# A change to a kernel

A Trainium2 kernel in raw Bass. Each change is traced through the code before it is run; then its result is given, and at the end why.

## The inputs

From the reference program:

~~~python
kernel_name = 'mk_vit_tower_d1_tok_img4096_r4_020dea'
~~~

The reference program's inputs, by name, type and shape:

~~~text
x: float32 [32, 64, 64, 2]
L0_tok_A_abslog: float32 [64, 64]
L0_tok_A_phase: float32 [64, 64]
L0_attn_wq: float32 [1024, 1024]
L0_attn_wk: float32 [1024, 1024]
L0_attn_wv: float32 [1024, 1024]
L0_attn_wo: float32 [1024, 1024]
L0_ffn_qweight: int32 [8, 1024, 32]
L0_ffn_lut4: float32 [1024, 16]
L0_ffn_lut8: float32 [1024, 256]
L0_ffn_bias: float32 [1024]
~~~

## The kernel

This version passes the check below. Parts that the changes do not touch are left out, as marked.

~~~python
from contextlib import ExitStack
import numpy as np
import concourse.bass as bass
import concourse.mybir as mybir
F32, F16, I32, U16 = mybir.dt.float32, mybir.dt.float16, mybir.dt.int32, mybir.dt.uint16
ALU, ACT, AX = mybir.AluOpType, mybir.ActivationFunctionType, mybir.AxisListType
P = 128
IMAGES, T, N = 32, 64, 64
L = 1024
TOKENS = IMAGES * T
TILES = TOKENS // P
IMGS = P // T
HEADS, HD = 32, 32
KT = L // P
HALF = 512
L1, L2, L3, L4 = 4, 256, 16, 16
HC = 4
STAGES = 4
CHUNKS = T // HC
PIECES = 4 * KT
# ... lines 21 to 27 left out
J = 74
# ... lines 29 to 33 left out
LUT = 16
# ... lines 35 to 37 left out
TERMS = LUT - 1
def shape_constants():
# ... lines 40 to 45 left out
    m = np.concatenate([16.0 * np.arange(L3), np.arange(L4), 256.0 * np.arange(L1), [1.0]])
    mults = np.broadcast_to(m, (P, JM)).astype(np.float32)
# ... lines 48 to 53 left out
def build(nc, a, out):
    ctx = ExitStack()
    with ctx:
# ... lines 57 to 60 left out
        h0_dram = nc.dram_tensor("h0_scratch", (L1, IMAGES, T, L2), F32, kind="Internal").ap()
        h1_dram = nc.dram_tensor("h1_scratch", (TILES, P, L), F32, kind="Internal").ap()
        wf_dram = nc.dram_tensor("wf_scratch", (P, 4 * 2, DQ_STEPS, P), F16, kind="Internal").ap()
        h0_rows = h0_dram.rearrange("a c h l -> a (c h) l").rearrange("a (n p) l -> n p a l", p=P)
        weights = sb("weights", [P, PIECES, 2, L], F16)
# ... lines 66 to 90 left out
        A = carver()
        w_stage = A(F32, STAGES, L)
        table = A(F32, T, J)
        abslog, phase = A(F32, T), A(F32, T)
        gr, gi, g_t1, g_t2, g_t3 = (A(F32, T) for _ in range(5))
        gp1, gp2, gp_t = (A(F32, T, L1) for _ in range(3))
        mults_s = A(F32, JM)
# ... lines 98 to 104 stand in the diff
        B = carver()
        scores = B(F32, 2, CH, T)
        o_n = B(F32, L)
        o_t = B(F16, 2, KT, P)
        p_t = B(F16, 2, CH, P)
        h_in = B(F32, L)
        x_t = B(F16, 2, KT, P)
        q_t, k_t = B(F16, 2, KT, P), B(F16, 2, KT, P)
# ... lines 113 to 118 left out
        dq_lut = B(F32, LUT)
        dq_w = B(F32, HALF)
        dq_term = B(F32, 2, HALF)
        dq_idx = B(U16, HALF)
        dq_mask = B(U16, 4, HALF)
        dq_planes = dq_mask[:, 3].bitcast(I32).rearrange("p (w a) -> p w a", w=WORDS)
# ... lines 125 to 135 left out
        xc_t = C(F16, 2, 2, KT, P)
        xn = C(F32, 2, L)
        wf = weights[:, 0:KT, :, :].rearrange("p k s o -> p (k s o)").rearrange("p (k s t o) -> p k s t o", k=4, s=2, t=DQ_STEPS)
        banks = [ctx.enter_context(nc.psum_tensor(f"bank{i}", [P, HALF], F32)) for i in range(8)]
# ... lines 140 to 146 stand in the diff
            "v_pe v_hi_ready v_lo_ready s_pe s_masked s_max s_sub s_exp pt_pe pt_hi pt_lo av_pe av_inv o_ready "
            "ot_pe ot_hi ot_lo wo_pe h1_ready res_loaded h1_stored zeros_ready "
            "dq_loaded lut_loaded lut_ready dq_step dqt_pe dqt_hi dqt_lo dq_stored "
            "wf_loaded wf_last_loaded eps_b eps_c carrier_ready bias_loaded hc_loaded_0 hc_loaded_1 hc_loaded_2 hc_loaded_3 cln_step cvar_ready crstd_ready cxn_ready cb_ready cxt_pe cxt_hi cxt_lo f_pe f_out out_stored_0 out_stored_1 out_stored_2 out_stored_3").split()}
# ... lines 151 to 161 left out
        def col(name):
            s, n = COLS[name]
            return slice(s, s + n)
        @block.sync
        def _(sp):
            for dst, name in ((abslog, "abslog_t"), (phase, "phase_t"), (mults_s, "c_mults")):
                sp.dma_start(dst, a[name]).then_inc(S["ab_loaded"], 16)
            for dst, name in ((ident[:], "c_ident"), (rot_c[:], "c_rot"), (mask[:], "c_mask"), (shifts[:], "c_shifts")):
                sp.dma_start(dst, a[name]).then_inc(S["const_loaded"], 16)
            def load_piece(m, slot, first=False):
                if not first:
                    sp.wait_ge(S["w_lo"], m - STAGES + 1)
                sp.dma_start(w_stage[:, slot], a["w_t"][m]).then_inc(S[f"w_loaded_{slot}"], 16)
            def load_pieces(m0, m1):
# ... lines 176 to 199 stand in the diff
            four_chunks(CHUNKS // STAGES - 1, last=True)
            for par in range(2):
                sp.wait_ge(S[f"h0_stored_{par}"], 16 * CHUNKS // 2)
            def load_h(t):
                sp.dma_start(h_in.rearrange("p (a l) -> p a l", a=L1), h0_rows[t]).then_inc(S["h_loaded"], 16)
# ... lines 205 to 212 left out
            def turn(t, more, more_ln):
# ... lines 214 to 216 left out
                if not (isinstance(t, int) and t == 0):
                    sp.wait_ge(S["dq_sum"], TERMS * t)
                sp.dma_start(dq_words, a["qwords"][t]).then_inc(S["dq_loaded"], 16)
                sp.dma_start(dq_lut, a["lut4_steps"][t]).then_inc(S["lut_loaded"], 16)
# ... lines 221 to 226 left out
                sp.dma_start(h_res.rearrange("p (a l) -> p a l", a=L1), h0_rows[t]).then_inc(S["res_loaded"], 16)
# ... lines 228 to 239 left out
            def prefetch_c():
                sp.wait_ge(S["v_pe"], 2 * TILES)
                sp.wait_ge(S["q_stacked"], 16 * 12 * TILES)
                sp.wait_ge(S["k_stacked"], 16 * 12 * TILES)
# ... lines 244 to 248 left out
                sp.wait_ge(S["av_pe"], NCH * TILES)
# ... lines 250 to 253 left out
            load_pieces(CHUNKS + STAGES, 3 * KT + KT // 2)
            stack(q_t, q3, (0, 1, 0), 0, S["q_stacked"], S["qt_hi"], S["qt_lo"])
            load_pieces(3 * KT + KT // 2, PIECES)
            stack(k_t, k3, (0, 0, 1), 0, S["k_stacked"], S["kt_hi"], S["kt_lo"])
            turn(0, True, True)
            with sp.Fori(1, TILES - 2) as t:
                turn(t, True, True)
            turn(TILES - 2, True, False)
            turn(TILES - 1, False, False)
            sp.wait_ge(S["h1_stored"], 16 * TILES)
# ... lines 264 to 278 left out
            for slot in range(SLOTS):
                sp.wait_ge(S[f"out_stored_{slot}"], 16 * TILES // SLOTS)
        @block.tensor
        def _(pe):
            def mix(g, par, first=False):
# ... lines 284 to 288 left out
                for h in range(HC):
                    o = banks[2 * par + h // 2][:, (h % 2) * L2:(h % 2 + 1) * L2]
                    nc.tensor.matmul(o, w_pow[:, par, h], q1_pow[:, par, h], start=True, stop=False)
                    last = nc.tensor.matmul(o, w_pow[:, par, h], q2_pow[:, par, h], start=False, stop=True)
                    if h % 2:
                        last.then_inc(S["mixed"], 1)
# ... lines 295 to 299 left out
            def transpose8(src, b0, b1, done):
                for k in range(KT):
                    last = nc.tensor.transpose((b0 if k < 4 else b1)[:, (k % 4) * P:(k % 4 + 1) * P],
                                               src[:, k * P:(k + 1) * P], ident[:])
                    if k % 4 == 3:
                        last.then_inc(done, 1)
            def product(bank, x, w, half, done, part=(0, KT)):
                for k in range(*part):
                    for n, (xp, wp) in enumerate(((0, 0), (0, 1), (1, 0))):
                        last = nc.tensor.matmul(bank[:, :], x[:, xp, k], w(k, wp, half), start=(k == 0 and n == 0),
                                                stop=(k == KT - 1 and n == 2))
                if part[1] == KT:
                    last.then_inc(done, 1)
            def w_of(mat):
                return lambda k, part, half: weights[:, mat * KT + k, part, half * HALF:(half + 1) * HALF]
            FRONT, BACK = (0, KT // 2), (KT // 2, KT)
# ... lines 316 to 320 left out
            def weight_transposes(t):
                pe.wait_ge(S["dq_sum"], TERMS * (t + 1))
                for k in range(4):
                    last = nc.tensor.transpose(out_bank[:, k * P:(k + 1) * P], dq_w[:, k * P:(k + 1) * P], ident[:])
                last.then_inc(S["dqt_pe"], 1)
            def body(t, att, qkv, ln):
                u = t + 1
                if qkv:
                    pe.wait_ge(S["xt_lo"], 2 * u + 2)
                    if att and not (isinstance(t, int) and t == 0):
# ... lines 331 to 335 left out
                def score_chunk(c):
                    for b in range(2):
                        if c:
                            pe.wait_ge(S["s_masked"], 16 * t + 4 * c - 2 + 2 * b)
                        for h in range(4):
                            head = c * CH + b * 4 + h
                            last = nc.tensor.matmul(M[b][:, h * P:(h + 1) * P], q3[0:96, head], k3[0:96, head],
                                                    start=True, stop=True)
                        last.then_inc(S["s_pe"], 1)
                def prob_transposes(c):
                    pe.wait_ge(S["s_exp"], 8 * t + 2 * c + 2)
                    for b in range(2):
                        if c:
                            pe.wait_ge(S["pt_lo"], 8 * t + 2 * c - 1 + b)
                        for h in range(4):
                            last = nc.tensor.transpose(M[2 + b][:, h * P:(h + 1) * P], probs[:, c % 2, b * 4 + h], ident[:])
                        last.then_inc(S["pt_pe"], 1)
                def values_chunk(c):
# ... lines 354 to 358 left out
                    for h in range(CH):
# ... lines 360 to 363 left out
                        last = nc.tensor.matmul(o, p_t[:, 1, h], v_hi[:, head], start=False, stop=True)
                    last.then_inc(S["av_pe"], 1)
                if att:
                    if not (isinstance(t, int) and t == 0):
                        pe.wait_ge(S["ot_lo"], 2 * t)
                    score_chunk(0)
                if qkv:
                    product(G[0], x_t, Q, 0, S["q_pe"], BACK)
                if att:
                    score_chunk(1)
                if qkv:
# ... lines 375 to 381 stand in the diff
                    product(G[1], x_t, Q, 1, S["q_pe"], BACK)
                    product(G[2], x_t, K, 0, S["k_pe"], FRONT)
                if att:
# ... lines 385 to 391 stand in the diff
                    if att:
                        pe.wait_ge(S["s_masked"], 16 * t + 16)
                    transpose8(rot, M[0], M[1], S["qt_pe"])
                    product(G[0], x_t, K, 1, S["k_pe"], FRONT)
                if att:
                    values_chunk(1)
                    prob_transposes(2)
                if qkv:
                    product(G[0], x_t, K, 1, S["k_pe"], BACK)
                    if not att:
                        pe.wait_ge(S["w_lo"], 3 * KT)
                    product(G[1], x_t, V, 0, S["v_pe"], FRONT)
                if att:
                    values_chunk(2)
                    prob_transposes(3)
                if qkv:
# ... lines 408 to 410 left out
                if qkv:
# ... lines 412 to 416 left out
                if att and not qkv:
# ... lines 418 to 420 left out
                if att:
                    pe.wait_ge(S["o_ready"], 4 * t + 4)
                    if qkv:
                        pe.wait_ge(S["qt_lo"], 2 * u + 2)
                    transpose8(o_n, M[0], M[1], S["ot_pe"])
                if qkv:
# ... lines 427 to 429 left out
                if att:
                    if isinstance(t, int) and t == 0:
                        pe.wait_ge(S["w_lo"], PIECES)
                    pe.wait_ge(S["ot_lo"], 2 * t + 2)
                    if qkv:
                        pe.wait_ge(S["v_lo_ready"], 2 * u + 1)
                    product(G[0], o_t, O, 0, S["wo_pe"])
                    if qkv:
                        weight_transposes(t)
                    product(G[1], o_t, O, 1, S["wo_pe"])
                    if not qkv:
                        weight_transposes(t)
            pe.wait_ge(S["xn_ready"], 1)
            pe.wait_ge(S["h0_copied"], 2 * CHUNKS)
            transpose8(h_in, M[2], M[3], S["xt_pe"])
            pe.wait_ge(S["xt_lo"], 2)
            pe.wait_ge(S["w_lo"], 2 * KT)
# ... lines 447 to 449 left out
            with pe.Fori(1, TILES - 2) as t:
                body(t, True, True, True)
            body(TILES - 2, True, True, False)
            body(TILES - 1, True, False, False)
# ... lines 454 to 460 left out
            def pair(g, first=False, last=False):
                for par in range(2):
# ... lines 463 to 466 left out
                    elif par:
                        pe.wait_ge(S["h1_ready"], 2 * TILES)
# ... lines 469 to 480 left out
        def _(act):
            act.wait_ge(S["logs_ready"], 1)
            nc.scalar.activation(powers, powers, ACT.Exp).then_inc(S["powers_ready"], 1)
            re, im, both = slice(0, N), slice(N, P), slice(0, P)
            def sine(name, rows, m, sign):
                nc.scalar.activation(table[rows, :, col(name)], turns[rows, :, m], ACT.Sin,
                                     scale=sign * UNDER_TWO_PI).then_inc(S["table_sin"], 1)
            def cosine(name, rows, m, sign):
                bias_at = half_pi[rows, 0:1] if sign > 0 else half_pi[rows, 1:2]
                nc.scalar.activation(table[rows, :, col(name)], turns_abs[rows, :, m], ACT.Sin, bias=bias_at,
                                     scale=-sign * UNDER_TWO_PI).then_inc(S["table_sin"], 1)
            act.wait_ge(S["turns_ready"], 1)
# ... lines 493 to 497 left out
            act.wait_ge(S["turns_ready"], 2)
# ... lines 499 to 506 left out
            def piece_hi(g, slot):
                act.wait_ge(S[f"w_loaded_{slot}"], 16 * (g + 1))
                nc.scalar.activation(weights[:, STAGES * g + slot, 0], w_stage[:, slot], ACT.Copy, scale=WS).then_inc(S["w_hi"], 1)
            def pieces_hi(m0, m1):
                for g in range(m0 // STAGES, m1 // STAGES):
                    for slot in range(STAGES):
                        piece_hi(g, slot)
            def four_chunks(g, first=False):
                for k in range(STAGES):
                    n, par = STAGES * g + k, k % 2
                    if k < STAGES - 1:
                        piece_hi(g, k + 1)
                    else:
                        piece_hi(g + 1, 0)
                    for b in range(2):
                        act.wait_ge(S["mixed"], 2 * n + b + 1)
                        if first and k < 2:
                            if b == 0:
                                act.wait_ge(S["table_ready"], 3)
                                act.wait_ge(S["x_ready"], 1)
                        else:
                            act.wait_ge(S[f"h0_stored_{par}"], 16 * (2 * g + k // 2))
                        nc.scalar.activation(h0_stage[:, par, 2 * b:2 * b + 2].rearrange("p h l -> p (h l)"),
                                             banks[2 * par + b][:, :], ACT.Copy).then_inc(S["h0_copied"], 1)
            piece_hi(0, 0)
            four_chunks(0, True)
            with act.Fori(1, CHUNKS // STAGES) as g:
                four_chunks(g)
# ... lines 535 to 547 left out
            def body(t, att, qkv, ln):
# ... lines 549 to 559 left out
                def p_hi(c):
                    for b in range(2):
                        act.wait_ge(S["pt_pe"], 8 * t + 2 * c + b + 1)
                        if b == 0:
                            act.wait_ge(S["av_pe"], 4 * t + c)
                        nc.scalar.activation(p_t[:, 0, 4 * b:4 * b + 4].rearrange("p k t -> p (k t)"), M[2 + b][:, :],
                                             ACT.Copy, scale=PS).then_inc(S["pt_hi"], 1)
                def dq_terms(v0, v1):
                    if v0 == 0:
                        act.wait_ge(S["lut_loaded"], 16 * t + 16)
                    for v in range(v0, v1):
                        act.wait_ge(S["dq_masked"], LUT * t + v + 1)
                        if v and not (isinstance(t, int) and TERMS * t + v <= 2):
                            act.wait_ge(S["dq_sum"], TERMS * t + max(v - 2, 0))
                        nc.scalar.activation(dq_term[:, v % 2] if v else dq_w, dq_mask[:, v % 4], ACT.Copy,
                                             scale=dq_lut[:, v:v + 1]).then_inc(S["dq_termed"], 1)
                def dq_hi():
                    act.wait_ge(S["dqt_pe"], t + 1)
                    act.wait_ge(S["dq_stored"], 16 * t)
                    nc.scalar.activation(dq_t[:, :, 0], out_bank[:, :].rearrange("p (k o) -> p k o", k=4), ACT.Copy,
# ... lines 580 to 587 stand in the diff
                    dq_terms(2, 4)
                    exps(3)
                    p_hi(2)
                    dq_terms(4, 6)
                    p_hi(3)
                    hi8(xc_t[:, 0], M[2], M[3], S["cxt_pe"], S["cxt_hi"], 0, XS)
# ... lines 594 to 600 stand in the diff
                    exps(0)
                if qkv:
                    act.wait_ge(S["kt_pe"], 2 * u)
                    if att:
                        act.wait_ge(S["h1_stored"], 16 * t)
                    scale_half(u, 0, G[0], S["q_pe"], S["q_scaled"])
                if att:
                    p_hi(0)
                    exps(1)
                    dq_terms(0, 2)
                if qkv:
                    scale_half(u, 1, G[1], S["q_pe"], S["q_scaled"])
                if att:
                    p_hi(1)
                    dq_terms(2, 4)
                    exps(2)
                    exps(3)
                    dq_terms(4, 6)
                if qkv:
                    act.wait_ge(S["q_stacked"], 16 * 12 * u)
                    hi8(q_t, M[0], M[1], S["qt_pe"], S["qt_hi"], 2 * u, 1.0)
                    if not att:
                        pieces_hi(3 * KT, 3 * KT + KT // 2)
                    scale_half(u, 0, G[2], S["k_pe"], S["k_scaled"])
                if att:
                    dq_terms(6, 8)
                    p_hi(2)
                if qkv:
                    scale_half(u, 1, G[0], S["k_pe"], S["k_scaled"])
                if att:
                    p_hi(3)
                    dq_terms(8, 12)
                if qkv:
# ... lines 634 to 640 stand in the diff
                    dq_terms(12, 14)
                    act.wait_ge(S["wo_pe"], 2 * t)
                    hi8(o_t, M[0], M[1], S["ot_pe"], S["ot_hi"], 2 * t, 1.0)
                    dq_terms(14, 16)
                if qkv:
# ... lines 646 to 649 left out
                    dq_hi()
            act.wait_ge(S["const_loaded"], 64)
            hi8(x_t, M[2], M[3], S["xt_pe"], S["xt_hi"], 0, XS)
            for m in range(2 * KT + 1, 3 * KT):
# ... lines 654 to 659 stand in the diff
            body(TILES - 2, True, True, False)
            body(TILES - 1, True, False, False)
            def c_turn(t, par):
                act.wait_ge(S["f_pe"], 2 * t - 2) if not (isinstance(t, int) and t < 2) else None
                hi8(xc_t[:, par], M[0], M[1], S["cxt_pe"], S["cxt_hi"], 2 * t, XS)
            c_turn(1, 1)
            with act.Fori(1, TILES // 2) as g:
# ... lines 667 to 669 left out
        def _(dve):
            V = nc.vector
            st = Step(dve, S["table_step"])
# ... lines 673 to 678 left out
            dve.wait_ge(S["ab_loaded"], 48)
            ph_k, u_turn = g_t1, g_t2
            st.link(V.tensor_scalar(ph_k, phase, 1.0 / TWO_PI, MAGIC, ALU.mult, ALU.add))
            st.link(V.tensor_scalar(ph_k, ph_k, MAGIC, None, ALU.subtract))
            st.link(V.scalar_tensor_tensor(phase, ph_k, -TWO_PI, phase, ALU.mult, ALU.add))
            st.link(V.tensor_scalar(u_turn, phase, 1.0 / TWO_PI, None, ALU.mult))
            full = [P, T, JM]
            st.link(V.tensor_tensor(turns, u_turn.unsqueeze(2).broadcast_to(full), mults_s.unsqueeze(1).broadcast_to(full), ALU.mult))
            st.link(V.tensor_scalar(turns_abs, turns, MAGIC, MAGIC, ALU.add, ALU.subtract))
            V.tensor_tensor(turns, turns, turns_abs, ALU.subtract).then_inc(S["turns_ready"], 1)
            dve.wait_ge(S["turns_ready"], 1)
            V.scalar_tensor_tensor(turns_abs, turns, -1.0, turns, ALU.mult, ALU.max).then_inc(S["turns_ready"], 1)
            st.link(V.tensor_tensor(g_t1, abslog, abslog, ALU.mult))
            st.link(V.tensor_tensor(g_t3, phase, phase, ALU.mult))
            st.link(V.tensor_tensor(g_t1, g_t1, g_t3, ALU.add))
            st.link(V.reciprocal(g_t1, g_t1))
            def times_powers(first, n, m):
                shape = [P, T, 2, n]
                v = table[:, :, first:first + 2 * n].rearrange("p t (two n) -> p t two n", two=2)
                V.tensor_tensor(v, v, powers[:, :, m].unsqueeze(2).broadcast_to(shape), ALU.mult).then_inc(S["table_ready"], 1)
            dve.wait_ge(S["powers_ready"], 1)
            dve.wait_ge(S["table_sin"], 8)
            times_powers(COLS["ar"][0], 1, AC)
            times_powers(COLS["p1"][0], L1, PC)
            ar, ai = table[:, :, col("ar")], table[:, :, col("ai")]
            a3 = lambda x: x.unsqueeze(2)
            dve.wait_ge(S["table_ready"], 2)
            st.link(V.tensor_scalar(ar, ar, 1.0, None, ALU.subtract))
            V.tensor_tensor(a3(gr), ar, a3(abslog), ALU.mult).then_inc(S["table_step"], 1)
            V.tensor_tensor(a3(g_t2), ai, a3(phase), ALU.mult).then_inc(S["table_step"], 1)
            V.tensor_tensor(a3(gi), ai, a3(abslog), ALU.mult).then_inc(S["table_step"], 1)
            st.n += 3
            st.link(V.tensor_tensor(a3(g_t3), ar, a3(phase), ALU.mult))
            V.tensor_tensor(gr, gr, g_t2, ALU.add).then_inc(S["table_step"], 1)
            st.n += 1
            st.link(V.tensor_tensor(gi, gi, g_t3, ALU.subtract))
            V.scalar_tensor_tensor(gr, gr, 2.0, g_t1, ALU.mult, ALU.mult).then_inc(S["table_step"], 1)
            st.n += 1
            st.link(V.scalar_tensor_tensor(gi, gi, 2.0, g_t1, ALU.mult, ALU.mult))
            s4 = [P, T, L1]
            p1, p2 = table[:, :, col("p1")], table[:, :, col("p2")]
            gr4, gi4 = a3(gr).broadcast_to(s4), a3(gi).broadcast_to(s4)
            st.link(V.tensor_tensor(gp1, p1, gr4, ALU.mult))
            st.link(V.tensor_tensor(gp_t, p2, gi4, ALU.mult))
            st.link(V.tensor_tensor(gp1, gp1, gp_t, ALU.add))
            st.link(V.tensor_tensor(gp2, p2, gr4, ALU.mult))
            st.link(V.tensor_tensor(gp_t, p1, gi4, ALU.mult))
            V.tensor_tensor(gp2, gp2, gp_t, ALU.subtract).then_inc(S["gp_ready"], 1)
            dve.wait_ge(S["table_sin"], 13)
            times_powers(COLS["y1"][0], L4, YC)
            dve.wait_ge(S["gp_ready"], 1)
            dve.wait_ge(S["table_ready"], 3)
            dve.wait_ge(S["x_ready"], 1)
            def piece_lo(m, slot):
                dve.wait_ge(S["w_hi"], m + 1)
                V.scalar_tensor_tensor(weights[:, m, 1], w_stage[:, slot], WS, weights[:, m, 0], ALU.mult,
                                       ALU.subtract).then_inc(S["w_lo"], 1)
            def pieces_lo(m0, m1):
                for m in range(m0, m1):
                    piece_lo(m, m % STAGES)
            def four_chunks(g, first=False):
                for k in range(STAGES):
                    n, par = STAGES * g + k, k % 2
                    hs = bass.ds(n * HC, HC)
# ... lines 743 to 751 stand in the diff
                                    table[:, hs, col("y1")].unsqueeze(2).broadcast_to(sq), ALU.mult).then_inc(S["q1_ready"], 1)
                    dve.wait_ge(S["wt_mult"], n + 1)
                    dve.wait_ge(S["w_mult"], n + 1)
                    V.tensor_tensor(w_pow[:, par], w_pow[:, par], w_tmp[:, par], ALU.add).then_inc(S["w_ready"], 1)
                    piece_lo(n, k)
            four_chunks(0, True)
            with dve.Fori(1, CHUNKS // STAGES) as g:
                four_chunks(g)
            def lo8(dst, b0, b1, ready, done, count, scale):
                for b, bank in enumerate((b0, b1)):
                    dve.wait_ge(ready, count + b + 1)
                    V.scalar_tensor_tensor(dst[:, 1, 4 * b:4 * b + 4].rearrange("p k t -> p (k t)"), bank[:, :], scale,
                                           dst[:, 0, 4 * b:4 * b + 4].rearrange("p k t -> p (k t)"), ALU.mult,
# ... lines 765 to 773 left out
            def norm_b(t):
                dve.wait_ge(S["rstd_ready"], t + 1)
                V.tensor_scalar(h_in, h_in, mv[:, 0:1], rstd[:, 1:2], ALU.subtract, ALU.mult).then_inc(S["xn_ready"], 1)
            def rotate_half(u, half, bank, ready, done):
# ... lines 778 to 780 left out
                V.scalar_tensor_tensor(o[:, 0], b[:, 1], rot_c[:, 2:3], o[:, 0], ALU.mult, ALU.add).then_inc(done, 1)
                V.scalar_tensor_tensor(o[:, 1], b[:, 0], rot_c[:, 1:2], o[:, 1], ALU.mult, ALU.add).then_inc(done, 1)
            def values_half(u, half, bank):
                dve.wait_ge(S["v_hi_ready"], 2 * u + half + 1)
                hs = slice(16 * half, 16 * half + 16)
                V.scalar_tensor_tensor(v_lo[:, hs, 0:HD], bank[:, :].rearrange("p (h d) -> p h d", d=HD), XS / (XS * WS),
                                       v_hi[:, hs, 0:HD], ALU.mult, ALU.subtract).then_inc(S["v_lo_ready"], 1)
            def stats_c(t, g, slot):
                norm_stats(hc[:, slot], statc, mvc, t, (S[f"hc_loaded_{slot}"], 16 * g + 16), S["cln_step"], S["cvar_ready"])
            def norm_c(t, slot, first=False):
                if not first:
                    dve.wait_ge(S["cxt_pe"], 2 * t - 2)
                dve.wait_ge(S["crstd_ready"], t + 1)
                V.tensor_scalar(xn[:, slot % 2], hc[:, slot], mvc[:, 0:1], rstdc[:, 1:2], ALU.subtract,
                                ALU.mult).then_inc(S["cxn_ready"], 1)
            def bias_c(t, slot):
                dve.wait_ge(S["cxn_ready"], t + 1)
                V.tensor_tensor(hc[:, slot], hc[:, slot], bias, ALU.add).then_inc(S["cb_ready"], 1)
            DQ = PLANES + 7
            def body(t, att, qkv, ln):
                u = t + 1
                dq = Step(dve, S["dq_step"], DQ, t)
                def masked(c):
                    for b in range(2):
                        dve.wait_ge(S["s_pe"], 8 * t + 2 * c + b + 1)
                        if b == 0:
                            dve.wait_ge(S["s_exp"], 8 * t + 2 * c - 2 if c >= 2 else 8 * t)
                        for i in range(IMGS):
                            r = slice(i * T, i * T + T)
                            src = M[b][r, :].rearrange("p (h s) -> p h s", h=4)[:, :, i * T:i * T + T]
                            V.tensor_tensor(scores[r, c % 2, 4 * b:4 * b + 4], src, mask[r, :].unsqueeze(1).broadcast_to([T, 4, T]),
                                            ALU.add).then_inc(S["s_masked"], 1)
                    dve.wait_ge(S["s_masked"], 16 * t + 4 * c + 4)
                    V.reduce_max(mx[:, c % 2], scores[:, c % 2], AX.X).then_inc(S["s_max"], 1)
                def p_lo(c):
                    for b in range(2):
                        dve.wait_ge(S["pt_hi"], 8 * t + 2 * c + b + 1)
                        V.scalar_tensor_tensor(p_t[:, 1, 4 * b:4 * b + 4].rearrange("p k t -> p (k t)"), M[2 + b][:, :], PS,
                                               p_t[:, 0, 4 * b:4 * b + 4].rearrange("p k t -> p (k t)"), ALU.mult,
                                               ALU.subtract).then_inc(S["pt_lo"], 1)
                def normalise(c):
                    dve.wait_ge(S["av_pe"], 4 * t + c + 1)
                    o = out_bank[:, 0:CH * VW].rearrange("p (h d) -> p h d", d=VW)
                    V.reciprocal(inv.unsqueeze(2), o[:, :, HD:VW]).then_inc(S["av_inv"], 1)
# ... lines 825 to 827 left out
                    V.tensor_tensor(o_n[:, c * CH * HD:(c + 1) * CH * HD].rearrange("p (h d) -> p h d", d=HD), o[:, :, 0:HD],
                                    inv.unsqueeze(2).broadcast_to([P, CH, HD]), ALU.mult).then_inc(S["o_ready"], 1)
                def dq_index():
                    dve.wait_ge(S["dq_loaded"], 16 * t + 16)
                    dve.wait_ge(S["dqt_pe"], t)
                    dve.wait_ge(S["dq_termed"], LUT * t)
                    d4 = dq_planes.rearrange("p w (a k) -> p w a k", a=PLANES)
                    s4 = [P, WORDS, 4]
                    for pl in range(PLANES):
                        V.tensor_tensor(d4[:, :, pl], dq_words[:, pl].unsqueeze(2).broadcast_to(s4),
                                        shifts[:, 4 * pl:4 * pl + 4].unsqueeze(1).broadcast_to(s4),
# ... lines 839 to 842 left out
                def dq_nibbles():
                    full = [P, WORDS, PLANES * 4]
                    dq.link(V.tensor_tensor(dq_planes, dq_planes, shifts[:, 16:32].unsqueeze(1).broadcast_to(full),
# ... lines 846 to 850 left out
                    codes = dq_w.bitcast(I32)
                    dq.link(V.tensor_tensor(codes.rearrange("p (w m k) -> p w m k", m=8, k=4),
                                            d4[:, :, 0].unsqueeze(2).broadcast_to(full),
                                            shifts[:, 32:40].unsqueeze(1).unsqueeze(3).broadcast_to(full),
# ... lines 855 to 865 stand in the diff
                                           ALU.mult, ALU.subtract).then_inc(S["dqt_lo"], 1)
                def residual(half):
                    dve.wait_ge(S["wo_pe"], 2 * t + half + 1)
                    r = h_res[:, half * HALF:(half + 1) * HALF]
# ... lines 870 to 881 stand in the diff
                    stats_c(0, 0, 0)
                    normalise(1)
                    dq_masks(4, 8)
                    p_lo(2)
                    norm_c(0, 0, first=True)
                    normalise(2)
# ... lines 888 to 896 stand in the diff
                    residual(0)
                    residual(1)
                    dq_lo()
                    return
                if att:
                    masked(0)
                    dq_index()
                    masked(1)
                if qkv:
                    rotate_half(u, 0, G[0], S["q_scaled"], S["q_rotated"])
                if att:
                    dq_nibbles()
                    dq_masks(0, 4)
                    p_lo(0)
                    masked(2)
                if qkv:
                    rotate_half(u, 1, G[1], S["q_scaled"], S["q_rotated"])
                if att:
                    normalise(0)
                    masked(3)
                    p_lo(1)
                if ln:
                    norm_stats_b(t + 2)
                if att:
                    dq_masks(4, 8)
                if qkv:
                    lo8(q_t, M[0], M[1], S["qt_hi"], S["qt_lo"], 2 * u, 1.0)
                    if not att:
                        pieces_lo(3 * KT, 3 * KT + KT // 2)
                    rotate_half(u, 0, G[2], S["k_scaled"], S["k_rotated"])
                if att:
                    normalise(1)
                    p_lo(2)
                if ln:
                    norm_b(t + 2)
                if att:
                    dq_masks(8, 12)
                if qkv:
                    rotate_half(u, 1, G[0], S["k_scaled"], S["k_rotated"])
                if att:
                    normalise(2)
                    p_lo(3)
                    normalise(3)
# ... lines 940 to 947 stand in the diff
                if qkv:
                    values_half(u, 1, G[2])
                if ln:
                    lo8(x_t, M[2], M[3], S["xt_hi"], S["xt_lo"], 2 * t + 4, XS)
# ... lines 952 to 956 left out
            dve.wait_ge(S["const_loaded"], 64)
            norm_stats_b(0)
            norm_b(0)
            lo8(x_t, M[2], M[3], S["xt_hi"], S["xt_lo"], 0, XS)
            pieces_lo(2 * KT, 3 * KT)
            norm_stats_b(1)
# ... lines 963 to 968 stand in the diff
            body(TILES - 2, True, True, False)
            body(TILES - 1, True, False, False)
            def sum_half(t, slot, half):
                if half == 0:
# ... lines 973 to 976 left out
                V.scalar_tensor_tensor(r, bank[:, :], 1.0 / (XS * WS), r, ALU.mult, ALU.add).then_inc(S["f_out"], 1)
            stats_c(1, 0, 1)
            norm_c(1, 1, first=True)
            bias_c(1, 1)
            def four(g, last=False):
                for slot in range(SLOTS):
                    t = SLOTS * g + slot
                    sum_half(t, slot, 0)
                    if not last or slot < SLOTS - 1:
                        lo8(xc_t[:, 1 - slot % 2], M[0], M[1], S["cxt_hi"], S["cxt_lo"], 2 * t + 2, XS)
                    if not last or slot < SLOTS - 2:
# ... lines 988 to 991 left out
            with dve.Fori(0, TILES // SLOTS - 1) as g:
                four(g)
            four(TILES // SLOTS - 1, last=True)
        @block.gpsimd
        def _(pool):
            Gp = nc.gpsimd
            full = [P, T, JM]
            pool.wait_ge(S["ab_loaded"], 48)
            Gp.tensor_tensor(powers, abslog.unsqueeze(2).broadcast_to(full), mults_s.unsqueeze(1).broadcast_to(full),
                             ALU.mult).then_inc(S["logs_ready"], 1)
            shape = [P, T, 2, L3]
            x12 = table[:, :, 0:2 * L3].rearrange("p t (two n) -> p t two n", two=2)
            pool.wait_ge(S["powers_ready"], 1)
            pool.wait_ge(S["table_sin"], 9)
            Gp.tensor_tensor(x12, x12, powers[:, :, XC].unsqueeze(2).broadcast_to(shape), ALU.mult).then_inc(S["x_ready"], 1)
# ... lines 1007 to 1032 stand in the diff
                pool.wait_ge(step, t + 1)
                Gp.tensor_tensor(r[:, 1:2], r[:, 0:1], minus_half[:], ALU.pow).then_inc(done, 1)
            eps_b, eps_c = S["eps_b"], S["eps_c"]
            def body(t, att, ln):
                def dq_adds(v0, v1):
                    for v in range(v0, v1):
                        pool.wait_ge(S["dq_termed"], LUT * t + v + 1)
                        if v > 1:
                            pool.wait_ge(S["dq_sum"], TERMS * t + v - 1)
                        Gp.tensor_tensor(dq_w, dq_w, dq_term[:, v % 2], ALU.add).then_inc(S["dq_sum"], 1)
                def less_max(c):
                    pool.wait_ge(S["s_max"], 4 * t + c + 1)
                    Gp.tensor_tensor(scores[:, c % 2], scores[:, c % 2], mx[:, c % 2].unsqueeze(2).broadcast_to([P, CH, T]),
                                     ALU.subtract).then_inc(S["s_sub"], 1)
                if att:
                    less_max(0)
                    less_max(1)
                    dq_adds(1, 2)
                    less_max(2)
                    dq_adds(2, 4)
                    less_max(3)
                if ln:
                    inv_std(t + 2, S["var_ready"], mv, rstd, S["rstd_ready"], eps_b)
# ... lines 1056 to 1062 stand in the diff
            pool.wait_ge(S["w_ready"], CHUNKS)
            Gp.memset(v_hi[:, :, HD:VW], 1.0)
            Gp.memset(v_lo[:, :, HD:VW], 0.0)
            Gp.memset(probs, 0.0).then_inc(S["zeros_ready"], 1)
            inv_std(1, S["var_ready"], mv, rstd, S["rstd_ready"], eps_b)
            body(0, True, True)
            with pool.Fori(1, TILES - 2) as t:
                body(t, True, True)
            body(TILES - 2, True, False)
            body(TILES - 1, True, False)
            with pool.Fori(1, TILES) as t:
                inv_std(t, S["cvar_ready"], mvc, rstdc, S["crstd_ready"], eps_c)
def kernel(x, L0_tok_A_abslog, L0_tok_A_phase, L0_attn_wq, L0_attn_wk, L0_attn_wv, L0_attn_wo, L0_ffn_qweight,
# ... lines 1076 to 1080 left out
    arrays = {
        "c_t": lay(np.tile(np.asarray(x).transpose(2, 1, 3, 0).reshape(N, CHUNKS, HC, 2, IMAGES).transpose(1, 0, 2, 3, 4),
# ... lines 1083 to 1085 left out
        "w_t": lay(np.stack([np.asarray(w).T.reshape(KT, P, L) for w in (L0_attn_wq, L0_attn_wk, L0_attn_wv, L0_attn_wo)])
                   .reshape(PIECES, P, L)),
        "qwords": lay(np.asarray(L0_ffn_qweight)[0:PLANES].reshape(PLANES, L // P, P, 2, WORDS).transpose(1, 3, 2, 0, 4)
                      .reshape(DQ_STEPS, P, PLANES, WORDS)),
        "lut4_steps": lay(np.repeat(np.asarray(L0_ffn_lut4).reshape(L // P, P, LUT), 2, axis=0)),
        "bias_rows": lay(np.broadcast_to(np.asarray(L0_ffn_bias)[None, :], (P, L))),
# ... lines 1092 to 1095 left out
    out = nc.dram_tensor("out_h", (TILES, P, L), F32, kind="ExternalOutput").ap()
    build(nc, aps, out)
    r = run_bass_kernel_spmd(nc, [{"in_" + n: v for n, v in arrays.items()}], core_ids=[0])
    return r.results[0]["out_h"].reshape(IMAGES, T, L)
~~~

## The check

Each version is built for the chip and then run in the instruction-level simulator with its race detector on. The run must end, and the outputs must be finite and agree with the reference within bounds. A version can fail by a data race, a semaphore race, a deadlock, NaN or inf, wrong values, a read of memory that it has not written, or a refusal by the build. The simulator fills memory that was never written with NaN and refuses most reads of bytes that still belong to an earlier tile.

## Change 1, to the kernel above

~~~diff
--- before.py
+++ after.py
@@ -98,7 +98,7 @@
         q1_pow, q2_pow = A(F32, 2, HC, L2), A(F32, 2, HC, L2)
         w_pow, w_tmp = A(F32, 2, HC, L1 * IMAGES), A(F32, 2, HC, L1 * IMAGES)
         h0_stage = A(F32, 2, HC, L2)
-        c_in = A(F32, 2, HC, 2, IMAGES)
+        c_in = A(F32, STAGES, HC, 2, IMAGES)
         A2 = carver()
         A2(F32, STAGES * L + T * J + 7 * T + 3 * T * L1 + JM)
         turns, turns_abs, powers = (A2(F32, T, JM) for _ in range(3))
@@ -140,7 +140,7 @@
         G, M = banks[0:3], banks[3:7]
         out_bank = banks[7]
         S = {n: sem(n) for n in (
-            "const_loaded ab_loaded c_loaded_0 c_loaded_1 w_loaded_0 w_loaded_1 w_loaded_2 w_loaded_3 table_step turns_ready table_sin logs_ready powers_ready table_ready x_ready gp_ready "
+            "const_loaded ab_loaded c_loaded_0 c_loaded_1 c_loaded_2 c_loaded_3 w_loaded_0 w_loaded_1 w_loaded_2 w_loaded_3 table_step turns_ready table_sin logs_ready powers_ready table_ready x_ready gp_ready "
             "q1_ready q2_ready w_mult wt_mult w_ready mixed h0_copied h0_stored_0 h0_stored_1 w_hi w_lo "
             "h_loaded dq_masked dq_termed dq_sum ln_step var_ready rstd_ready xn_ready xt_pe xt_hi xt_lo "
             "q_pe q_scaled q_rotated qt_pe qt_hi qt_lo q_stacked k_pe k_scaled k_rotated kt_pe kt_hi kt_lo k_stacked "
@@ -176,24 +176,24 @@
                 with sp.Fori(m0 // STAGES, m1 // STAGES) as g:
                     for slot in range(STAGES):
                         load_piece(STAGES * g + slot, slot)
-            def load_c_chunk(n, par, first=False):
+            def load_c_chunk(n, slot, first=False):
                 if not first:
-                    sp.wait_ge(S["w_ready"], n - 1)
-                sp.dma_start(c_in[:, par], a["c_t"][n]).then_inc(S[f"c_loaded_{par}"], 16)
+                    sp.wait_ge(S["w_ready"], n - STAGES + 1)
+                sp.dma_start(c_in[:, slot], a["c_t"][n]).then_inc(S[f"c_loaded_{slot}"], 16)
             def mixer_store(n, par):
                 sp.wait_ge(S["h0_copied"], 2 * n + 2)
                 sp.dma_start(h0_dram[:, :, bass.ds(n * HC, HC)].rearrange("a c h l -> (a c) h l"),
                              h0_stage[:, par]).then_inc(S[f"h0_stored_{par}"], 16)
-            for n in range(2):
+            for n in range(STAGES):
                 load_c_chunk(n, n, True)
             for m in range(STAGES):
                 load_piece(m, m, True)
             def four_chunks(g, last=False):
                 for k in range(STAGES):
                     n = STAGES * g + k
+                    if not last:
+                        load_c_chunk(n + STAGES, k)
                     load_piece(n + STAGES, k)
-                    if not last or k < 2:
-                        load_c_chunk(n + 2, k % 2)
                     mixer_store(n, k % 2)
             with sp.Fori(0, CHUNKS // STAGES - 1) as g:
                 four_chunks(g)
@@ -375,7 +375,11 @@
                     if att:
                         pe.wait_ge(S["h1_ready"], 2 * t)
                     product(G[1], x_t, Q, 1, S["q_pe"], FRONT)
-                if att:
+                if att and not qkv:
+                    score_chunk(2)
+                    prob_transposes(0)
+                    score_chunk(3)
+                elif att:
                     prob_transposes(0)
                     score_chunk(2)
                 if qkv:
@@ -385,7 +389,8 @@
                     pe.wait_ge(S["dqt_lo"], t)
                     values_chunk(0)
                     prob_transposes(1)
-                    score_chunk(3)
+                    if qkv:
+                        score_chunk(3)
                 if qkv:
                     product(G[2], x_t, K, 0, S["k_pe"], BACK)
                     pe.wait_ge(S["q_rotated"], 4 * u + 4)
@@ -580,8 +585,8 @@
                                          scale=WS).then_inc(S["dqt_hi"], 1)
                 if not qkv:
                     exps(0)
+                    p_hi(0)
                     exps(1)
-                    p_hi(0)
                     dq_terms(0, 2)
                     exps(2)
                     p_hi(1)
@@ -594,7 +599,6 @@
                     dq_terms(6, 8)
                     act.wait_ge(S["wo_pe"], 2 * t)
                     hi8(o_t, M[0], M[1], S["ot_pe"], S["ot_hi"], 2 * t, 1.0)
-                    dq_terms(8, 16)
                     dq_hi()
                     return
                 if att:
@@ -634,7 +638,6 @@
                     act.wait_ge(S["k_stacked"], 16 * 12 * u)
                     hi8(k_t, M[2], M[3], S["kt_pe"], S["kt_hi"], 2 * u, 1.0)
                     if not att:
-                        pieces_hi(3 * KT + KT // 2, PIECES)
                         act.wait_ge(S["zeros_ready"], 1)
                     values_half(u, 0, G[1])
                 if att:
@@ -654,6 +657,7 @@
                 piece_hi(m // STAGES, m % STAGES)
             body(-1, False, True, False)
             hi8(x_t, M[2], M[3], S["xt_pe"], S["xt_hi"], 2, XS)
+            pieces_hi(3 * KT + KT // 2, PIECES)
             body(0, True, True, True)
             with act.Fori(1, TILES - 2) as t:
                 body(t, True, True, True)
@@ -743,9 +747,9 @@
                     sq, sw = [P, HC, L3, L4], [P, HC, L1, IMAGES]
                     if not (first and k < 2):
                         dve.wait_ge(S["mixed"], 2 * (n - 1))
-                    dve.wait_ge(S[f"c_loaded_{par}"], 16 * (2 * g + k // 2 + 1))
+                    dve.wait_ge(S[f"c_loaded_{k}"], 16 * (g + 1))
                     w4 = w_pow[:, par].rearrange("p h (a b) -> p h a b", b=IMAGES)
-                    V.tensor_tensor(w4, c_in[:, par, :, 0].unsqueeze(2).broadcast_to(sw), gp1[:, hs].unsqueeze(3).broadcast_to(sw),
+                    V.tensor_tensor(w4, c_in[:, k, :, 0].unsqueeze(2).broadcast_to(sw), gp1[:, hs].unsqueeze(3).broadcast_to(sw),
                                     ALU.mult).then_inc(S["w_mult"], 1)
                     V.tensor_tensor(q1_pow[:, par].rearrange("p h (a b) -> p h a b", b=L4),
                                     table[:, hs, col("x1")].unsqueeze(3).broadcast_to(sq),
@@ -855,11 +859,19 @@
                                             ALU.logical_shift_right))
                     dq.link(V.tensor_scalar(codes, codes, 15, None, ALU.bitwise_and))
                     dq.link(V.tensor_copy(dq_idx, codes))
-                def dq_masks(v0, v1):
-                    if v0:
+                def dq_masks(v0, v1, wait=True):
+                    if v0 and wait:
                         dve.wait_ge(S["dq_termed"], LUT * t + v0)
                     for v in range(v0, v1):
                         V.tensor_scalar(dq_mask[:, v % 4], dq_idx, float(v), None, ALU.is_equal).then_inc(S["dq_masked"], 1)
+                def dq_rest(v0, v1):
+                    dve.wait_ge(S["dq_sum"], TERMS * t + v0 - 1)
+                    dq_masks(v0, v1, wait=False)
+                    for v in range(v0, v1):
+                        dve.wait_ge(S["dq_masked"], LUT * t + v + 1)
+                        dve.wait_ge(S["dq_sum"], TERMS * t + v - 1)
+                        V.scalar_tensor_tensor(dq_w, dq_mask[:, v % 4], dq_lut[:, v:v + 1], dq_w, ALU.mult,
+                                               ALU.add).then_inc(S["dq_sum"], 1)
                 def dq_lo():
                     dve.wait_ge(S["dqt_hi"], t + 1)
                     V.scalar_tensor_tensor(dq_t[:, :, 1], out_bank[:, :].rearrange("p (k o) -> p k o", k=4), WS, dq_t[:, :, 0],
@@ -870,12 +882,12 @@
                     V.scalar_tensor_tensor(r, (G[0], G[1])[half][:, :], 1.0 / (XS * WS), r, ALU.mult, ALU.add).then_inc(S["h1_ready"], 1)
                 if not qkv:
                     masked(0)
+                    masked(1)
                     dq_index()
-                    masked(1)
+                    masked(2)
+                    p_lo(0)
                     dq_nibbles()
                     dq_masks(0, 4)
-                    masked(2)
-                    p_lo(0)
                     masked(3)
                     normalise(0)
                     p_lo(1)
@@ -888,9 +900,10 @@
                     p_lo(3)
                     normalise(3)
                     lo8(xc_t[:, 0], M[2], M[3], S["cxt_hi"], S["cxt_lo"], 0, XS)
-                    dq_masks(8, 12)
                     lo8(o_t, M[0], M[1], S["ot_hi"], S["ot_lo"], 2 * t, 1.0)
-                    dq_masks(12, 16)
+                    dve.wait_ge(S["lut_loaded"], 16 * t + 16)
+                    dq_rest(8, 12)
+                    dq_rest(12, 16)
                     dve.wait_ge(S["bias_loaded"], 16)
                     bias_c(0, 0)
                     dve.wait_ge(S["res_loaded"], 16 * t + 16)
@@ -940,8 +953,6 @@
                     dq_masks(12, 16)
                 if qkv:
                     lo8(k_t, M[2], M[3], S["kt_hi"], S["kt_lo"], 2 * u, 1.0)
-                    if not att:
-                        pieces_lo(3 * KT + KT // 2, PIECES)
                     values_half(u, 0, G[1])
                 if att:
                     lo8(o_t, M[0], M[1], S["ot_hi"], S["ot_lo"], 2 * t, 1.0)
@@ -963,6 +974,7 @@
             norm_b(1)
             body(-1, False, True, False)
             lo8(x_t, M[2], M[3], S["xt_hi"], S["xt_lo"], 2, XS)
+            pieces_lo(3 * KT + KT // 2, PIECES)
             body(0, True, True, True)
             with dve.Fori(1, TILES - 2) as t:
                 body(t, True, True, True)
@@ -1007,26 +1019,25 @@
             pool.wait_ge(S["gp_ready"], 1)
             pool.wait_ge(S["table_ready"], 3)
             pool.wait_ge(S["x_ready"], 1)
-            def chunk(g, par, first=False):
-                n = 2 * g + par
-                hs = bass.ds(n * HC, HC)
-                sq, sw = [P, HC, L3, L4], [P, HC, L1, IMAGES]
-                pool.wait_ge(S[f"c_loaded_{par}"], 16 * (g + 1))
-                if not first:
-                    pool.wait_ge(S["w_ready"], n - 1)
-                Gp.tensor_tensor(w_tmp[:, par].rearrange("p h (a b) -> p h a b", b=IMAGES),
-                                 c_in[:, par, :, 1].unsqueeze(2).broadcast_to(sw),
-                                 gp2[:, hs].unsqueeze(3).broadcast_to(sw), ALU.mult).then_inc(S["wt_mult"], 1)
-                if not first:
-                    pool.wait_ge(S["mixed"], 2 * (n - 1))
-                Gp.tensor_tensor(q2_pow[:, par].rearrange("p h (a b) -> p h a b", b=L4),
-                                 table[:, hs, col("x2")].unsqueeze(3).broadcast_to(sq),
-                                 table[:, hs, col("y2")].unsqueeze(2).broadcast_to(sq), ALU.mult).then_inc(S["q2_ready"], 1)
-            chunk(0, 0, True)
-            chunk(0, 1, True)
-            with pool.Fori(1, CHUNKS // 2) as g:
-                chunk(g, 0)
-                chunk(g, 1)
+            def four_chunks(g, first=False):
+                for k in range(STAGES):
+                    n, par = STAGES * g + k, k % 2
+                    hs = bass.ds(n * HC, HC)
+                    sq, sw = [P, HC, L3, L4], [P, HC, L1, IMAGES]
+                    pool.wait_ge(S[f"c_loaded_{k}"], 16 * (g + 1))
+                    if not (first and k < 2):
+                        pool.wait_ge(S["w_ready"], n - 1)
+                    Gp.tensor_tensor(w_tmp[:, par].rearrange("p h (a b) -> p h a b", b=IMAGES),
+                                     c_in[:, k, :, 1].unsqueeze(2).broadcast_to(sw),
+                                     gp2[:, hs].unsqueeze(3).broadcast_to(sw), ALU.mult).then_inc(S["wt_mult"], 1)
+                    if not (first and k < 2):
+                        pool.wait_ge(S["mixed"], 2 * (n - 1))
+                    Gp.tensor_tensor(q2_pow[:, par].rearrange("p h (a b) -> p h a b", b=L4),
+                                     table[:, hs, col("x2")].unsqueeze(3).broadcast_to(sq),
+                                     table[:, hs, col("y2")].unsqueeze(2).broadcast_to(sq), ALU.mult).then_inc(S["q2_ready"], 1)
+            four_chunks(0, True)
+            with pool.Fori(1, CHUNKS // STAGES) as g:
+                four_chunks(g)
             def inv_std(t, var, mean_var, r, done, step=None):
                 pool.wait_ge(var, t + 1)
                 Gp.tensor_tensor(r[:, 0:1], mean_var[:, 1:2], eps[:], ALU.add).then_inc(step, 1)
@@ -1056,7 +1067,7 @@
                 elif isinstance(t, int) and t == TILES - 1:
                     inv_std(0, S["cvar_ready"], mvc, rstdc, S["crstd_ready"], eps_c)
                 if att:
-                    dq_adds(4, LUT)
+                    dq_adds(4, LUT // 2 if isinstance(t, int) and t == TILES - 1 else LUT)
             inv_std(0, S["var_ready"], mv, rstd, S["rstd_ready"], eps_b)
             for par in range(2):
                 pool.wait_ge(S[f"h0_stored_{par}"], 16 * CHUNKS // 2)
~~~

### Trace

1. Hunks in order.
 - `c_in` grows from 2 to `STAGES` slots in carve A.
 - New semaphores `c_loaded_2` and `c_loaded_3`.
 - SP loads four c chunks ahead, each issued before its weight piece.
 - PE, last body only: `score_chunk(2)` before `prob_transposes(0)`, with `score_chunk(3)` moved up after it.
 - ACT, last body: `p_hi(0)` before `exps(1)`; `dq_terms(8, 16)` gone.
 - ACT and DVE: pieces 28..31 leave `body(-1)` and run after the following `x_t` split.
 - DVE: `c_in[:, k]` indexing; new `dq_rest`; reordered last body.
 - Pool: `four_chunks` over four slots; `dq_adds(4, 8)` in the last tile.

2. Space and overlay of `c_in`. A slot is 4*2*32 floats = 1 KiB per partition, so growth is 2 KiB. Before it, A holds 4096 (`w_stage`) + 4736 (`table`) + 448 + 768 + 37 = 10085 floats. Then come 4096 (q powers), 2048 (`w_pow`, `w_tmp`) and 2048 (`h0_stage`): `c_in` spans floats 18277..19301, ending at byte 77204. The overlay A2 starts at 10085 and holds 3*64*37 = 7104, ending at 17189. The early loads of slots 2 and 3 therefore do not touch `turns` or `powers`. The carver's limit stands in left-out lines; the total cannot be formed.

3. Can a later tile of B sharing the added 2 KiB be written too soon? SP's B loads follow both `h0_stored` waits. Pool's memsets follow `pool.wait_ge(S["w_ready"], CHUNKS)`. `w_ready` for a chunk follows `w_mult` and `wt_mult`, the two readers of `c_in`. Closed.

4. c slots. SP at n=0 loads chunk 4 into slot 0 after `w_ready` >= 1; at n=5, chunk 9 into slot 1 after >= 6; at n=11, chunk 15 into slot 3 after >= 12. In every case the slot's old chunk has been consumed by both engines. Chunk n's reader waits `c_loaded_{k}` >= 16*(g+1): chunk 0 needs 16, chunk 9 (g=2) 48, chunk 15 (g=3) 64. Each slot gets four loads, never two in flight, since `w_ready` follows both engines' waits. The `last` group loads none, and chunks 0..15 are covered.

5. Does loading c first deadlock SP? At iteration n it waits for w_ready n+1. DVE chunk n needs `mixed` 2*(n-1), hence copies and stores of older chunks that SP has already issued. The preceding `piece_lo(n-1)` needs piece n-1, loaded at iteration n-5 or at the start. The ACT conversion of piece n-1 precedes the copy of chunk n-2. No cycle.

6. Pool. For n=2, the wait `w_ready` >= 1 protects `w_tmp[:, 0]`, and `mixed` >= 2 protects `q2_pow[:, 0]`. n=3 and n=15 use 2 / 4 and 14 / 28. These match the two-slot reuse.

7. Pieces 28..31. SP loads piece 28 after `w_lo` >= 25 and piece 31 after >= 28. Pieces 24..27 are still converted in `body(-1)`, so SP reaches `stack(k_t...)`. ACT now does `hi8(k_t)`, the value halves and `hi8(x_t)` first; none needs pieces 28 and up, because V is pieces 16..23. PE asks `w_lo` >= `PIECES` only before the O product of body 0, after both moved calls. The listed order holds no cycle; PE lines 408-416 are left out.

8. `w_stage` occupies the first 16 KiB of A. If B starts at the same base, `scores`, `o_n`, `o_t` and `p_t`, 4 KiB each, fall on its slots. Can body 0 overwrite piece 28 or 31 while DVE reads it? The first writer of `scores` is DVE's own `masked(0)`, behind `pieces_lo` in program order. The Trainium skill says VectorE is a strict FIFO and the next op waits for the pipe to empty, with its warning limited to read-after-write. This is a write after a read. ACT's `p_hi(0)` on `p_t` depends on `pt_pe`, `s_exp`, `s_sub` and `s_max`, hence on DVE work after `pieces_lo`. ACT's reads precede `w_hi`, on which `piece_lo` waits. `o_n` is DVE-written; `o_t` comes later through `ot_pe`. Closed by the `s_max` chain.

9. Last body, t=15, scores. `score_chunk(2)` waits `s_masked` >= 246 and 248: `masked(0)` gives 244 and `masked(1)` 248, so each M bank is read before its overwrite. `score_chunk(3)` waits 250 and 252 from `masked(2)`. DVE's `masked(2)` waits `s_exp` >= 122, from `exps(0)`, before reusing `scores[:, 0]`; `masked(3)` waits 124, from `exps(1)`.

10. Cycle test there. DVE does masked 0 and 1, `dq_index`, masked 2, `p_lo(0)`. `p_lo(0)` needs ACT `p_hi(0)`, which needs `prob_transposes(0)`, which needs `score_chunk(2)`, which needs `masked(1)`: earlier on DVE. Then `dq_masks(0, 4)` feeds ACT `dq_terms(0, 2)`, which lets Pool pass `dq_adds(1, 2)` to `less_max(2)`, for `exps(2)`. `masked(3)` needs `exps(1)` and `score_chunk(3)`, neither of which is behind it. `prob_transposes(1)` needs `s_exp` 124 and `pt_lo` from `p_lo(0)`. ACT `dq_terms(2, 4)` precedes `exps(3)`, which needs `less_max(3)` after `dq_adds(2, 4)`. `dq_masks(4, 8)` needs `dq_termed` 244, reached after `p_hi(1)`. No cycle among printed waits; the inside of `exps` is left out.

11. `dq_rest(8, 12)`. TERMS*15 = 225. DVE waits `dq_sum` >= 232, which Pool reaches with v=1..7. Pool's v=7 add waited `dq_termed` >= 248, so ACT has finished reading masks 4..7 before slots 0..3 are rewritten. For v=8 the waits are `dq_masked` >= 249 and `dq_sum` >= 232; the op gives 233. v=11 gives 236. `dq_rest(12, 16)` waits 236, so the old masks are consumed; v=15 gives 240. PE's `weight_transposes(15)` waits 15*16 = 240. Exact.

12. Can two incrementers of `dq_sum` confuse a wait? Pool's highest wait is 231 and ACT's 230, for v=7; DVE increments only after 232, when Pool is finished. All increments form one chain. No ambiguity.

13. Operands: `dq_mask` U16 in SBUF, `dq_lut[:, v:v + 1]` a [P,1] F32 scalar, and `dq_w` F32 in place. VectorE converts U16 stream elements. The LUT read is covered by `lut_loaded` >= 256. The in-place chain has a wait between every pair, as the Trainium skill requires for same-engine read-after-write. The sum is the same mask-times-LUT accumulation.

14. `dq_termed` now ends at 248, not 256. Every printed wait on it fits: `dq_index` needs 240 at t=15, the mask waits at most 244 and Pool's adds at most 248. Left-out SP lines cannot be judged. ACT `dq_hi` waits `dqt_pe` 16, after PE's 240. DVE reaches `dq_rest` after `lo8(o_t)`, whose inputs need none of it. No cycle.

15. Weighing: no fault emerges. The riskiest new access is DVE updating `dq_w` after Pool, closed by `dve.wait_ge(S["dq_sum"], TERMS * t + v0 - 1)`; the `w_stage` reuse is next. Remaining doubt is arena size and unseen waits. The forecast is a pass.

Verdict before the run: it passes the check (chance of passing: 83 in 100).

### Result

The version failed with a data race.

~~~text
RaceCondition: Single-core race (core 0)
WRITE(s_work) without proper synchronization with prior op READ(s_work) which is DVE instruction #140, but this WRITE is only synchronized with DVE instructions through #139.
Prior Instruction I-4063 : DVE TensorScalarPtr wait:S[w_hi]>=29 out=[dt.float16@s_weights_set+58368:[[65536, 128], [1, 1024]]] in=[dt.float32@s_work_set:[[20150, 128], [1, 1024]], 64, dt.float16@s_weights_set+57344:[[65536, 128], [1, 1024]]] op0=AluOpType.mult reverse0=False op1=AluOpType.subtract reverse1=False apply_transpose=False is_tensor_scalar_addr=False is_scalar_tensor_tensor=True is_tensor_tensor_scan=False negate_second_output=False  update:S[w_lo]++1
Current Instruction I-4072 : DVE TensorTensor wait:S[s_exp]>=0 out=[dt.float32@s_work_set:[[20150, 64], [1, 256]]] in=[dt.float32@bank3_set:[[512, 64], [128, 4], [1, 64]], dt.float32@s_mask_set:[[64, 64], [0, 4], [1, 64]]] op=AluOpType.add  update:S[s_masked]++1
~~~

## Why change 1 failed

Another version passed the same check. Against the failing version:

~~~diff
--- before.py
+++ after.py
@@ -975,6 +975,7 @@
             body(-1, False, True, False)
             lo8(x_t, M[2], M[3], S["xt_hi"], S["xt_lo"], 2, XS)
             pieces_lo(3 * KT + KT // 2, PIECES)
+            dve.wait_ge(S["w_lo"], PIECES)
             body(0, True, True, True)
             with dve.Fori(1, TILES - 2) as t:
                 body(t, True, True, True)
~~~

`piece_lo(28, 0)` is I-4063: it waits `w_hi` >= 29 and reads 1024 floats of `w_stage` slot 0 at the start of `s_work`. I-4072 is the first add of `masked(0)` at t=0. It waits `s_exp` >= 0 and writes the first 256 floats of `scores` on 64 partitions, at the same offset.

The deciding rule is the message's: the write is synchronized with DVE only through #139, while the read is #140. Program order between two DVE compute instructions does not count.

The route to #139 is likely `xt_lo`: body 0 on PE waits `2 * u + 2` = 4, reached at the second `lo8(x_t...)`, and DVE waits on PE's `s_pe`. The change put `pieces_lo(3 * KT + KT // 2, PIECES)` after that `lo8`, outside the wait. In the passing kernel it stood in `body(-1)`, before the `lo8`, so `xt_lo` = 4 covered it.

The repair's `dve.wait_ge(S["w_lo"], PIECES)` waits for all 32 splits before body 0, which truly orders the pair.

A chip is likely unharmed: the Trainium skill gives VectorE a strict FIFO queue (its PSUM page) and measures stale data only for read-after-write (its VectorE page), gone after one intervening op; here three pieces intervene. It does not measure write-after-read, so this is an inference, not run.

On a chip. Only the checker objects to this; by the code and the pages no harm to the result on a chip follows (not run).

The trace in hindsight. Step 8 found the exact pair and closed it wrongly: "The first writer of `scores` is DVE's own `masked(0)`, behind `pieces_lo` in program order." It assumed program order satisfies the race detector because the skill's warning is about read-after-write. That speaks to silicon, not to the check. The printed code already waits on DVE's own increments, as with `dve.wait_ge(S["turns_ready"], 1)` before DVE rereads `turns`.

Following DVE's waits in `masked(0)` would have shown the gap: `s_pe` rests on `xt_lo` = 4, earlier than the moved pieces, and `s_exp` >= 0 orders nothing. The closing "`s_max` chain" starts after `masked(0)`; it can cover the later writes to `p_t`, not this one.

Step 7 checked the move for deadlock only, without listing the ordering lost. The recounted numbers in steps 2, 4, 5, 9, 11 and 12 hold.

To carry over. When a read of staging memory is moved later past a semaphore increment, find which later wait still covers it before an overlaid buffer is written. For this race detector, program order between two VectorE compute instructions is not that wait, even for a write after a read.
